# A change to a kernel

A Trainium2 kernel in raw Bass. Each change is traced through the code before it is run; then its result is given, and at the end why.

## The inputs

From the reference program:

~~~python
kernel_name = 'mk_gnn_ffn_d1_gnn_r8_0d09bc'
_drawn_inputs = setup_inputs
def setup_inputs(seed: int=0):
    np.random.seed(seed)
    _w = jnp.asarray
    def _rec_inputs():
        import jax
        import jax.numpy as jnp
        _gk = jax.random.key(seed)
        x = -0.000125 + 0.9999 * jax.random.normal(jax.random.fold_in(_gk, 1), (8192, 512), jnp.float32)
        src = jax.random.randint(jax.random.fold_in(_gk, 2), (131072,), 0, 8192, jnp.int32)
        dst = jax.random.randint(jax.random.fold_in(_gk, 3), (131072,), 0, 8192, jnp.int32)
        _o = jnp.argsort(dst, stable=True)
        src = src[_o]
        dst = dst[_o]
        edge_weight = jax.random.uniform(jax.random.fold_in(_gk, 12), (131072,), jnp.float32, 0.0, 0.999998)
        return (x, src, dst, edge_weight)
    x, src, dst, edge_weight = _rec_inputs()
    def _L0_gnn_setup():
        import jax, jax.numpy as jnp
        import numpy as np
        N_NODES = 8192
        N_EDGES = 65536
        FEAT_DIM = 512
        EMBED_DIM = 512
        key = jax.random.key(seed)
        k1, k2, k3, k4, k5 = jax.random.split(key, 5)
        x = jax.random.normal(k1, (N_NODES, FEAT_DIM), dtype=jnp.float32)
        limit = float(np.sqrt(6.0 / (EMBED_DIM + FEAT_DIM)))
        weight = jax.random.uniform(k2, (EMBED_DIM, FEAT_DIM), dtype=jnp.float32, minval=-limit, maxval=limit)
        row = jax.random.randint(k3, (N_EDGES,), 0, N_NODES, dtype=jnp.int64)
        col = jax.random.randint(k4, (N_EDGES,), 0, N_NODES, dtype=jnp.int64)
        vals = jax.random.uniform(k5, (N_EDGES,), dtype=jnp.float32)
        return {'x': x, 'weight': weight, 'row': row, 'col': col, 'vals': vals}
    _L0_gnn_all = _L0_gnn_setup()
    _L0_gnn_in = {k: v for k, v in _L0_gnn_all.items() if k in ('weight',)}
    del _L0_gnn_all
    def _L0_ffn_setup():
        import jax, jax.numpy as jnp
        import numpy as np
        MARK_AX = 0
        OP_MUL = 1
        OPCODE_BASE = 2
        ALU_LO, ALU_HI = (64, 80)
        AX_CARRY_LO, AX_CARRY_HI = (96, 112)
        OUTPUT_LO, OUTPUT_HI = (128, 144)
        NIB_A, NIB_B, RESULT, OP_START = (0, 1, 2, 3)
        GE_DIM = 160
        N_POS = 8
        N_LAYERS = 7
        OPCODE = 27
        def _decode_nibble(x16):
            return jnp.argmax(x16 > 0.5, axis=-1).astype(x16.dtype)
        key = jax.random.key(seed)
        k1, k2, k3 = jax.random.split(key, 3)
        x_bd = jax.random.uniform(k1, (4, 1024, 512), dtype=jnp.float32)
        W = jax.random.normal(k2, (N_LAYERS, GE_DIM, GE_DIM), dtype=jnp.float32) * 0.05
        b = jax.random.normal(k3, (N_LAYERS, GE_DIM), dtype=jnp.float32) * 0.01
        return {'x_bd': x_bd, 'W': W, 'b': b}
    _L0_ffn_all = _L0_ffn_setup()
    _L0_ffn_in = {k: v for k, v in _L0_ffn_all.items() if k in ('W', 'b')}
    del _L0_ffn_all
    return {'x': x, 'src': src, 'dst': dst, 'edge_weight': edge_weight, 'L0_gnn_weight': _L0_gnn_in['weight'], 'L0_ffn_W': _L0_ffn_in['W'], 'L0_ffn_b': _L0_ffn_in['b']}
def setup_inputs(seed=0):
    import zlib
    import numpy as np
    out = dict(_drawn_inputs(seed))
    spreads = {}
    factors = {}
    for name, (base, spread) in spreads.items():
        noise = np.random.default_rng([zlib.crc32(name.encode()), seed]).standard_normal(out[name].shape)
        drawn = base * np.exp(spread * noise) if base else spread * noise
        out[name] = jnp.asarray(drawn.astype(out[name].dtype))
    for name, factor in factors.items():
        out[name] = (out[name] * factor).astype(out[name].dtype)
    return out
~~~

## The kernel

This version passes the check below. Parts that the changes do not touch are left out, as marked.

~~~python
from contextlib import ExitStack
from itertools import chain, islice
import concourse.bass as bass
from concourse import mybir
F32 = mybir.dt.float32
I32 = mybir.dt.int32
I16 = mybir.dt.int16
BF16 = mybir.dt.bfloat16
ALU = mybir.AluOpType
ACT = mybir.ActivationFunctionType
AX_X = mybir.AxisListType.X
def gnn_ffn(nc, x, src, dst, edge_weight, gnn_w, ffn_w, ffn_b, x_blocks, out):
    P = 128
    N, D = x.shape
    E = src.shape[0]
    T = N // P
    KD = D // P
    PARTS = 4
    NC = E // (P * PARTS)
    NS = NC + T - 1
    NSP = NC + T
    AHEAD = 8
    MORE = 2 * AHEAD
    CH = PARTS * NC
# ... lines 25 to 31 stand in the diff
    XS = 8
    FILLED = 44
    SR = 8
    AGG = 4
    TURN_SLOTS = 6
    FFN_AT = STAGED_PARTS * NC + 64
    LOADS = 16
    FIRST_LOADS = 4
    LT = T // LOADS
    LAST_STEPS = 40
    L, G = ffn_w.shape[0], ffn_w.shape[1]
    GH = G // 2
# ... lines 44 to 46 left out
    QT = T // QUARTERS
    GS = 216
    PASSES = -(-QT * P // GS)
# ... lines 50 to 56 stand in the diff
    IN_A, IN_B, IN_OP, RESULT = 0, 1, 3 + 27, 2
    NIB0, OUT0 = 64, 128
    EPS = 1e-5
    MAGIC = float(3 << 22)
    assert N == 1 << KEY and 1 << QB == NC * P and NC + T < D and T == 64 and 32 * PARTS <= P
    def sort_slots():
        yield "pack", 0, 0
        for k in range(1, QB + 1):
            if k > 7:
                yield "turn", k, 0
# ... lines 67 to 73 stand in the diff
            if 7 < k < QB:
                yield "turn", k, 1
                for _ in range(TURN_SLOTS):
                    yield "rest", k, 1
                yield "turned", k, 1
                for j in reversed(range(7)):
                    yield "keys", k, j
# ... lines 81 to 83 left out
        for what in ("maxima", "counts", "rows"):
            yield what + " summed", 0, 0
            for _ in range(TURN_SLOTS):
                yield "rest", 0, 0
            yield what, 0, 0
    TURNS = 2 * (QB - 7) - 1
    SORT_SLOTS = list(sort_slots())
# ... lines 91 to 120 stand in the diff
    LAST = (PARTS - 1) * NS
    TURN_LAYER = [LAST + 20 + 20 * l for l in range(L - 2)]
    READ_LAYER = [at + 10 for at in TURN_LAYER]
    PREPARE = [LAST + NC + (h + 1) * QT for h in range(QUARTERS - 1)]
    RANK = [PREPARE[0] + 12, PREPARE[1] + 14]
    PLACE = [at + 14 for at in RANK]
    FIRST_HOTS = PLACE[0] + 1
# ... lines 128 to 135 stand in the diff
            return {"keys": 1.0, "weights": 0.9, "turned": 0.9, "flip": 0.4, "rest": 0.5}.get(what, 0.7)
        found = [0] * (PARTS * NS)
        for part in range(1, PARTS):
            shares = [share(what) for g, (what, _, _) in left if g == part]
            first, end = max(0, (part - 1) * NS - LAST_STEPS), part * NS - LAST_STEPS
            room, at = (end - first) / sum(shares), 0.0
# ... lines 142 to 146 left out
    with ctx:
        def sb(name, shape, dt=F32):
            return ctx.enter_context(nc.sbuf_tensor(name, shape, dt))
        def sem(name):
            return ctx.enter_context(nc.semaphore(name))
        h_dram = nc.dram_tensor("h_rows", [N, D], F32, kind="Internal").ap()
        EARLY = 2 * LH * 2 * GP + 4 * GP + 4 * 2 * GS
        AT_S = RING * D
        AT_EARLY = AT_S + SR * P
        AT_IOTA = AT_EARLY + EARLY
# ... lines 157 to 159 left out
        REGION = AT_TAB + NSP + NC + T
        rows = sb("rows", [P, T * D + REGION])
        x1 = rows[:, 0:T * D].rearrange("p (t f) -> p t f", f=D)
        region = rows[:, T * D:T * D + REGION]
        summed_dram = nc.dram_tensor("summed_rows", [(T - KEPT) * P, D], F32, kind="Internal").ap()
        def carver(start, end):
            at = [start]
            def carve(n, dt=F32):
                at[0] += n
                assert at[0] <= end, (at[0], end)
# ... lines 170 to 181 stand in the diff
        wide_ring = rows[:, KEPT * D:T * D + AT_S].rearrange("p (s f) -> p s f", s=WIDE)
        ring = region[:, 0:AT_S].rearrange("p (s f) -> p s f", s=RING)
        def ring_of(g):
            return (wide_ring, WIDE) if g < STAGED_PARTS else (ring, RING)
        spread = region[:, AT_S:AT_EARLY].rearrange("p (s n) -> p s n", s=SR)
        carve = carver(AT_EARLY, AT_IOTA)
# ... lines 188 to 199 left out
        carve = carver(AT_DATA, AT_SORT)
        parts = [(carve(NC, I32), carve(NC), carve(NC)) for _ in range(PARTS)]
        dst_i, src_f, weight = ([part[i] for part in parts] for i in range(3))
        carve = carver(AT_SORT, AT_TAB)
        keys = [carve(NC), carve(NC)]
# ... lines 205 to 209 left out
        carve = carver(AT_TAB, REGION)
# ... lines 211 to 213 left out
        carve = carver(0, AT_EARLY)
# ... lines 215 to 222 left out
        carve = carver(AT_SORT, AT_TAB)
# ... lines 224 to 226 left out
        carve = carver(AT_DATA, AT_DATA + 3 * (PARTS - 1) * NC)
# ... lines 228 to 247 left out
        iota_p = sb("iota_p", [P, P])
        ident = sb("ident", [P, P])
        before = sb("before", [P, P])
        ones = sb("ones", [P, P])
        part_i = sb("part_i", [P, 1], I32)
# ... lines 253 to 263 stand in the diff
        eps = sb("eps", [P, 1])
        x_sum = sb("x_sum", [P, T])
        x_sq = sb("x_sq", [P, T])
        x_neg = sb("x_neg", [P, T])
        x_sd = sb("x_sd", [P, T])
        x_rstd = sb("x_rstd", [P, T])
        all_sum, all_sq = x_sum, x_sq
        neg_mean = sb("neg_mean", [P, 1])
        rev = sb("rev", [P, 64])
        bias = sb("bias", [GP, 2, L - 1])
        fw_out = sb("fw_out", [GP, 2])
        b_out = sb("b_out", [1, 1])
        psum = ctx.enter_context(nc.psum_tensor("psum", [P, 8 * D], F32))
# ... lines 277 to 283 stand in the diff
            return bank(5 + 2 * (h % 2))[0:PIECES, 0:GS]
        spread_bank, out_bank = bank(6)[:, 0:GS], bank(4)[0:1, 0:2 * GS]
        def turned_layer(l):
            return bank(5 + l % 2)[0:GH, 0:2 * G]
        turned_keys = bank(KEY_BANK)[:, 0:NC]
        turned_weights = bank(WEIGHT_BANK)[:, 0:NC]
        counted = bank(WEIGHT_BANK)[:, NC:NC + T + 1]
        s_w = sem("w_loaded")
        s_edge = [[sem(f"{what}_loaded{g}") for what in ("src", "dst", "weight")] for g in range(PARTS)]
        s_x = [sem(f"x_loaded{i}") for i in range(LOADS)]
        s_const = sem("constants")
        s_v = sem("vector_steps")
# ... lines 296 to 303 stand in the diff
        s_tab = sem("parts_tabled")
        s_sum, s_wmean, s_wc = sem("row_sums"), sem("w_means"), sem("w_centred")
        s_wtr, s_wev = sem("w_transposed"), sem("w_evacuated")
        s_mean = sem("x_means_known")
# ... lines 308 to 314 stand in the diff
        s_free = sem("slots_free")
        s_fill = sem("late_rows_filled")
        s_near = sem("needed_rows_stored")
# ... lines 318 to 352 left out
        block = ctx.enter_context(nc.Block())
# ... lines 354 to 358 left out
        def ranges(g, i):
            first, last = max(0, i - NC + 1), min(T - 1, i)
            return ({"min_val": g * T + 1 + first, "max_val": g * T + 1 + last},
                    {"min_val": g * NC + 1 + i - last, "max_val": g * NC + 1 + i - first})
        def not_below_zero(eng, loaded, wanted):
            for of, to in zip(loaded, wanted):
                eng.reg_alu(to, of, 0, ALU.max)
# ... lines 366 to 382 stand in the diff
        def _(sp):
            def load_edges(g):
                for to, given, done_by in zip((src_f[g].bitcast(I32), dst_i[g], weight[g]), (src, dst, edge_weight), s_edge[g]):
                    sp.dma_start(to, given.rearrange("(g p t) -> g p t", g=PARTS, p=P)[g]).then_inc(done_by, 16)
            def load_x(i):
                n = T // LOADS
                sp.dma_start(x1[:, i * n:(i + 1) * n, :],
                             x[i * n * P:(i + 1) * n * P, :].rearrange("(t p) f -> p t f", p=P)).then_inc(s_x[i], 16)
            def load_pair(b):
                if b >= XS // 2:
                    sp.wait_ge(s_mm, 2 * b - XS + 2)
                elif 2 * b >= XS - KD:
                    sp.wait_ge(s_wtr, KD)
# ... lines 396 to 406 left out
            to_fill = iter(range(FILLED, T, 2))
            more_x, more_edges = iter(range(FIRST_LOADS, LOADS)), iter(range(1, PARTS))
            for n in range(T):
                if n >= FILLED:
                    sp.wait_ge(s_fill, 16 * ((n - FILLED) // 2 + 1))
                sp.wait_ge(s_hev, n + 1)
                sp.dma_start(h_dram[n * P:(n + 1) * P, :], h_out[:, n % 4, :]).then_inc(s_hst[n % 4], 16)
                if n % 2:
                    if n // 2 + XS // 2 < T // 2:
                        load_pair(n // 2 + XS // 2)
                    late = next(to_fill, None) if n >= 2 * (LOADS - FIRST_LOADS) else None
                    if late is not None:
                        sp.dma_start(h_dram[late * P:(late + 2) * P, :], x[late * P:(late + 2) * P, :]).then_inc(s_fill, 16)
                    continue
                i = next(more_x, None)
                if i is not None:
                    load_x(i)
                    continue
                g = next(more_edges, None)
                if g is not None:
                    load_edges(g)
            def load_ffn():
                sp.wait_ge(s_fz, 3)
                for k in range(OUTS):
                    sp.wait_ge(s_summed[k], 16 * len(range(k, STAGED_PARTS * (T - KEPT), OUTS)))
# ... lines 432 to 459 left out
            late = OUT0 + 32
            def store_hots(h):
                for k, (first, n) in enumerate(HOT_TILES):
                    if first // QT == h:
                        sp.wait_ge(s_hot, k + 1)
                        sp.dma_start(out_v[:, first:first + n, OUT0:late], x1[:, first:first + n, OUT0:late]).then_inc(s_out, 16)
            for h in range(QUARTERS):
                t = slice(h * QT, (h + 1) * QT)
                sp.wait_ge(s_y, (h + 1) * QT)
                sp.dma_start(out_v[:, t, late:D], x1[:, t, late:D]).then_inc(s_out, 16)
# ... lines 470 to 476 left out
            with sp.If_ne(go, 0):
                sp.wait_ge(r_added, 1)
                for h in range(QUARTERS):
                    t = slice(h * QT, (h + 1) * QT)
                    sp.dma_start(out_v[:, t, OUT0:late], x1[:, t, OUT0:late]).then_inc(r_out, 16)
# ... lines 482 to 484 left out
        def _(pool):
            pool.iota(iota_p[:, :], [[1, P]], base=0, channel_multiplier=0,
                      allow_small_or_imprecise_dtypes=True).then_inc(s_const, 1)
            pool.iota(part_i[:, :], [[0, 1]], base=0, channel_multiplier=1).then_inc(s_const, 1)
# ... lines 489 to 492 left out
            pool.affine_select(out=ident[:, :], in_=ones[:, :], compare_op=ALU.is_equal, fill=0.0, base=0,
                               pattern=[[1, P]], channel_multiplier=-1).then_inc(s_const, 1)
            pool.affine_select(out=before[:, :], in_=ones[:, :], compare_op=ALU.is_gt, fill=0.0, base=0,
# ... lines 496 to 501 stand in the diff
            def slot_free(c):
                g, i = divmod(c, NC)
                if held[0] != c // MORE:
                    pool.wait_ge(s_tab, g + 1)
                    pool.reg_load(ends, chunk_end[row_of(g), i // MORE * MORE:(i // MORE + 1) * MORE])
                    held[0] = c // MORE
                not_below_zero(pool, ends[i % MORE:i % MORE + 1], [ended])
                pool.wait_ge(s_done, ended)
# ... lines 510 to 516 stand in the diff
                    pool.sem_inc(s_near, 1)
            for c in range(CH):
                g, i = divmod(c, NC)
                into, n_slots = ring_of(g)
                at = WIDE - n_slots + (c + 1) % n_slots
                if at in holds:
                    slot_free(holds[at])
                holds[at] = c
                if c >= RING:
                    pool.wait_ge(s_gat[c % RING], 16 * (c // RING))
                if i == 0:
                    pool.wait_ge(s_index, g + 1)
# ... lines 529 to 535 stand in the diff
                        pool.wait_ge(s_hst[u], 16 * (T // 4))
                pool.indirect_dma_start(
                    into[:, (c + 1) % n_slots, :], None, h_dram,
                    bass.IndirectOffsetOnAxis(ap=dst_i[g][:, i:i + 1], axis=0),
                ).then_inc(s_gat[c % RING], 16)
            for h in range(QUARTERS):
                pool.wait_ge(s_mark, h + 1)
                for n in range(h * QT, (h + 1) * QT):
                    pool.tensor_scalar(x1[:, n, :], x1[:, n, :], gain[:, n:n + 1], shift[:, n:n + 1],
                                       ALU.mult, ALU.add).then_inc(s_y, 1)
        @block.scalar
        def _(act):
# ... lines 548 to 558 left out
            act.activation(w_sum[:, KD:2 * KD], w_sum[:, 0:KD], ACT.Copy, scale=-1.0 / D).then_inc(s_wmean, 1)
# ... lines 560 to 563 left out
            def x_sums(n):
                act.wait_ge(s_x[n // LT], 16)
# ... lines 566 to 573 left out
            def x_deviations(b):
                act.wait_ge(s_sum, sums[0])
                act.activation(x_sd[:, b * LT:(b + 1) * LT], x_sq[:, b * LT:(b + 1) * LT], ACT.Sqrt, bias=eps[:, 0:1],
                               scale=1.0 / D).then_inc(s_sd, 1)
            def w_out(k):
                act.wait_ge(s_wtr, k + 1)
                act.activation(wT[:, k, :], bank(k), ACT.Copy).then_inc(s_wev, 1)
            def h_rows_out(n):
                act.wait_ge(s_mm, n + 1)
                if n % LT == 0:
                    act.wait_ge(s_rstd, n // LT + 1)
# ... lines 585 to 603 stand in the diff
                        x_sums(n)
                        yield
                    x_means(b)
                    yield
                    for n in range(b * LT, (b + 1) * LT):
# ... lines 609 to 613 left out
            def some_statistics(units):
                for _ in range(units):
                    next(known, None)
            act.wait_ge(s_v, 1)
            for k in range(KD):
                w_out(k)
# ... lines 620 to 626 stand in the diff
                g, n = divmod(u, T)
                return g * OUTSIDE + n - KEPT if n >= KEPT else None
            def load_seed(k):
# ... lines 630 to 638 left out
            def seed(u):
# ... lines 640 to 646 left out
                act.activation(bank((u + 1) % AGG), given, ACT.Copy).then_inc(s_seed, 1)
# ... lines 648 to 652 left out
            def add_up(u, n):
                act.wait_ge(s_done, ended[0])
                k = outside(u)
                if k is not None and u // T < STAGED_PARTS:
                    if k >= OUTS:
                        act.wait_ge(s_summed[k % OUTS], 16 * (k // OUTS))
                    act.activation(summed_out[:, k % OUTS, :], bank((u + 1) % AGG), ACT.Copy).then_inc(s_agg, 1)
                else:
                    act.activation(x1[:, n, :], bank((u + 1) % AGG), ACT.Copy).then_inc(s_agg, 1)
# ... lines 662 to 668 left out
            def read_pack(h):
                act.wait_ge(s_pk, h + 1)
                act.activation(packed[:, h % 2, :], pack_bank(h), ACT.Copy).then_inc(s_pke, 1)
# ... lines 672 to 680 left out
            for u in range(PARTS * T):
# ... lines 682 to 690 left out
                else:
                    act.wait_ge(s_done, ended[0])
                    act.activation(x1[:, n, :], bank((u + 1) % AGG), ACT.Copy, accum_out=all_sum[:, n:n + 1]).then_inc(s_agg, 1)
# ... lines 694 to 697 left out
                if g == PARTS - 1:
# ... lines 699 to 701 left out
                    act.activation(neg_mean[:, :], all_sum[:, n:n + 1], ACT.Copy, scale=-1.0 / D).then_inc(s_ev, 1)
# ... lines 703 to 724 left out
            with act.If_ne(go, 0):
                for h in range(QUARTERS):
                    with act.Fori(1, PASSES) as m:
                        act.reg_load(go, active[0:1, h, bass.ds(m, 1)])
                        with act.If_ne(go, 0):
                            act.reg_add(passes, passes, 1)
                            act.wait_ge(r_pk, passes)
                            act.activation(packed[:, 0, :], pack_bank(0), ACT.Copy).then_inc(r_pke, 1)
# ... lines 733 to 739 left out
        def _(dve):
            steps = [0]
            def step(ins):
                steps[0] += 1
                ins.then_inc(s_v, 1)
                dve.wait_ge(s_v, steps[0])
            step(dve.memset(eps[:, :], EPS))
            dve.wait_ge(s_const, 2)
            dve.tensor_copy(part_f[:, :], part_i[:, :])
# ... lines 749 to 756 stand in the diff
                    return a.rearrange("p (b s d) -> p b s d", s=2, d=1 << (j if j < 7 else j - 7))
                def pairs(a, j):
                    return both(a, j)[:, :, 0, :], both(a, j)[:, :, 1, :]
                def single(a, j):
                    return a.rearrange("p (b d) -> p b d", d=1 << (j if j < 7 else j - 7))
                for what, k, j in SORT_SLOTS:
                    if what == "pack":
                        dve.wait_ge(s_edge[g][0], 16)
                        dve.tensor_scalar(keys[1].bitcast(I32), src_f[g].bitcast(I32), KEY, 0x3C000000,
                                          ALU.logical_shift_left, ALU.bitwise_or).then_inc(s_sort[g], 1)
                        dve.wait_ge(s_edge[g][1], 16)
                        dve.wait_ge(s_sort[g], 1)
                        dve.tensor_tensor(keys[0].bitcast(I32), keys[1].bitcast(I32), dst_i[g], ALU.bitwise_or
                                          ).then_inc(s_sort[g], 1)
# ... lines 771 to 779 stand in the diff
                        if k == 1:
                            v = a.rearrange("p (b q) -> p b q", q=4)[:, :, 2:4]
                            dve.tensor_scalar(v, v, -1.0, None, ALU.mult).then_inc(s_sort[g], 1)
                        elif k < 7:
                            u = 1 << (k - 1)
                            v = a.rearrange("p (b q) -> p b q", q=4 * u)[:, :, u:3 * u]
                            dve.tensor_scalar(v, v, -1.0, None, ALU.mult).then_inc(s_sort[g], 1)
                        elif k == 7:
                            v = a.rearrange("p (b s q) -> p b s q", s=2, q=64)
# ... lines 789 to 810 stand in the diff
                        dve.tensor_tensor(to_low, low, high, ALU.min).then_inc(s_sort[g], 1)
                        done += 3
# ... lines 813 to 818 stand in the diff
                                            both(weights_now, j)[:, :, ::-1, :]).then_inc(s_sort[g], 1)
                        done += 2
                        now = 1 - now
                        half = 1 - half
# ... lines 823 to 844 stand in the diff
                                          ).then_inc(s_index, 1)
                    elif what == "source":
                        src_i = keys[1 - now].bitcast(I32)
                        step(dve.tensor_scalar(src_i, keys[now].bitcast(I32), KEY, N - 1,
                                               ALU.logical_shift_right, ALU.bitwise_and))
                        dve.tensor_copy(src_f[g], src_i).then_inc(s_fin[g], 1)
                    elif what == "maxima":
# ... lines 852 to 871 left out
                    elif what == "rows":
# ... lines 873 to 876 left out
                        dve.scalar_tensor_tensor(chunk_end[r, :], turned_weights[r, :], float(g * NS + 1),
                                                 iota_n[r, 0:NC], ALU.add, ALU.add).then_inc(s_tab, 1)
# ... lines 879 to 882 left out
            def invert(b):
                dve.wait_ge(s_sd, b + 1)
                dve.reciprocal(x_rstd[:, b * LT:(b + 1) * LT], x_sd[:, b * LT:(b + 1) * LT]).then_inc(s_rstd, 1)
# ... lines 886 to 898 left out
            def build(g, i):
# ... lines 900 to 909 left out
                dve.scalar_tensor_tensor(spread[:, slot % SR, :], iota_n[:, bass.ds((tile - (g * T + 1)) * P, P)],
                                         src_f[g][:, bass.ds(chunk - (g * NC + 1), 1)],
                                         weight[g][:, bass.ds(chunk - (g * NC + 1), 1)].to_broadcast([P, P]),
                                         ALU.is_equal, ALU.mult).then_inc(s_op, 1)
# ... lines 914 to 919 left out
            def done(ins):
# ... lines 921 to 923 left out
            def prepare(h):
# ... lines 925 to 928 left out
                dve.tensor_scalar(all_mean[:, t], all_sum[:, t], 1.0 / D, None, ALU.mult).then_inc(s_gain, 1)
# ... lines 930 to 932 left out
                dve.tensor_scalar(gain[:, t], all_rstd[:, t], 1.0, None, ALU.add).then_inc(s_gain, 1)
# ... lines 934 to 944 left out
                dve.tensor_tensor(nib, nib, wide(all_rstd, 64), ALU.mult).then_inc(s_norm, 1)
# ... lines 946 to 977 left out
            def slot_hots(h):
                for i in range(QT):
                    last = hot_of_tile(h, i, slot_hot(h))
                    if i == QT - 1:
                        last.then_inc(s_hotf, 1)
# ... lines 983 to 1002 left out
            dve.wait_ge(s_mm, T)
            following = chain(second, *[sort_edges(g) for g in range(2, PARTS)])
            for at, slots in enumerate(slots_with_steps()):
# ... lines 1006 to 1010 left out
                if at == SR:
                    dve.wait_ge(s_sd, LOADS)
# ... lines 1013 to 1028 left out
            def pick(first, n, unread):
                for i in range(n):
                    last = dve.scalar_tensor_tensor(unread[:, i, :], iota_n[:, 1:GS + 1], slot_of[:, first + i:first + i + 1],
# ... lines 1032 to 1049 left out
            def add_hots(h):
                buffer, packs = ((1, 2), (0, 3), (0, 3), (1, 4))[h]
                dve.wait_ge(s_pk, packs)
                for k, (first, n) in enumerate(HOT_TILES):
                    if first // QT == h:
                        known_slots(first, n)
                        dve.wait_ge(s_sp, h + 1)
                        pick(first, n, two_hots[:, buffer]).then_inc(s_spe, 1)
                        dve.wait_ge(s_spe, k + 1)
                        nibble_hots(first, n, done)
                        dve.wait_ge(s_y, first + n)
                        add_pairs(first, n).then_inc(s_hot, 1)
                        dve.wait_ge(s_hot, k + 1)
            dve.wait_ge(s_done, PARTS * NS)
# ... lines 1064 to 1086 left out
            with dve.If_ne(go, 0):
                dve.wait_ge(s_out, 16 * (2 * QUARTERS + len(HOT_TILES)))
                for h in range(QUARTERS):
                    t = slice(h * QT, (h + 1) * QT)
                    with dve.Fori(1, PASSES) as m:
                        dve.reg_load(go, active[0:1, h, bass.ds(m, 1)])
                        with dve.If_ne(go, 0):
                            dve.reg_add(passes, passes, 1)
                            again(dve.tensor_scalar(slot_of[:, t], slot_of[:, t], -float(GS), None, ALU.add))
                            for i in range(QT):
                                last = hot_of_tile(h, i, two_hots[:, 0])
                            last.then_inc(r_hotf, 1)
# ... lines 1099 to 1108 left out
        def _(pe):
            pe.wait_ge(s_const, 5)
            def turn_w():
                pe.wait_ge(s_wc, KD)
                for k in range(KD):
                    for j in range(KD):
                        last = pe.transpose(bank(k)[:, j * P:(j + 1) * P], w_load[:, j, k * P:(k + 1) * P], ident[:, :])
                    last.then_inc(s_wtr, 1)
            def multiply(n):
                pe.wait_ge(s_xt[n // 2 % (XS // 2)], 16 * (n // XS + 1))
                if n < 4:
                    pe.wait_ge(s_wev, KD)
                else:
# ... lines 1122 to 1139 stand in the diff
                last.then_inc(s_turn_w[g], 1)
            def turn_maxima(g):
                steps, buffer = progress(TURNS)
                pe.wait_ge(s_sort[g], steps)
                for b in range(NC // P):
                    last = pe.transpose(bank(KEY_BANK)[:, b * P:(b + 1) * P], keys[buffer][:, b * P:(b + 1) * P], ident[:, :])
                last.then_inc(s_stair[g], 1)
            def sum_counts(g):
                pe.wait_ge(s_fin[g], 2)
                blocks = NC // P
# ... lines 1150 to 1152 left out
                for b in range(blocks):
                    last = pe.matmul(counted[0:T, T:T + 1], below[:, b * T:(b + 1) * T], ones[:, 0:1],
                                     start=(b == 0), stop=(b == blocks - 1))
                last.then_inc(s_stair[g], 1)
            def sum_rows(g):
                buffer = progress(TURNS)[1]
                pe.wait_ge(s_fin[g], 3)
                pe.matmul(turned_keys, ones[0:T, :], over[:, 0:NC], start=True, stop=True)
                pe.matmul(counted[:, 0:T], ones[0:T, :], over[:, NC:NSP], start=True, stop=True)
                pe.matmul(turned_weights, ones[0:T - 1, :], keys[1 - buffer][0:T - 1, :],
                          start=True, stop=True).then_inc(s_stair[g], 1)
            turned = [0] * PARTS
            def of_sort(g, what):
# ... lines 1166 to 1174 stand in the diff
                    sum_counts(g)
                elif what == "rows summed":
                    sum_rows(g)
# ... lines 1178 to 1186 stand in the diff
                    pe.wait_ge(s_fwe, l - 1)
                for d in range(2):
                    for e in range(2):
                        o = d * G + e * GH
                        last = pe.transpose(turned_layer(l)[:, o:o + GH], fw_load[:, e, l, d * GH:(d + 1) * GH],
                                            ident[0:GH, 0:GH])
                last.then_inc(s_fwt, 1)
# ... lines 1194 to 1202 left out
            def sum_pack(h, hots, into):
                for i in range(QT):
                    last = pe.matmul(into, f_in[:, h * QT + i, 0:PIECES], hots[:, i, :], start=(i == 0), stop=(i == QT - 1))
# ... lines 1206 to 1255 left out
            def first_layer(e, of_pass):
                for s in range(2):
                    last = pe.matmul(halves(0)[e][:, s * GS:(s + 1) * GS], fw_in[0:PIECES, s, half_rows[e]], packed[:, of_pass, :],
# ... lines 1259 to 1263 left out
            def last_layer():
                for d in range(2):
                    last = pe.matmul(out_bank, fw_out[:, d:d + 1], act_f[:, (L - 2) % 2, d, :],
# ... lines 1267 to 1284 left out
            pe.wait_ge(s_agg, PARTS * T)
            begin_pass(0)
            for h in range(QUARTERS):
                for l in range(L - 1):
                    if l:
                        for d in range(2):
                            pe.wait_ge(s_fa[d], h * (L - 1) + l)
                            for e in range(2):
                                last = layer(l, d, e)
                                if d == 1:
                                    last.then_inc(s_fs[e], 1)
# ... lines 1296 to 1316 left out
            with pe.If_ne(go, 0):
                for h in range(QUARTERS):
                    with pe.Fori(1, PASSES) as m:
                        pe.reg_load(go, active[0:1, h, bass.ds(m, 1)])
                        with pe.If_ne(go, 0):
# ... lines 1322 to 1327 left out
                            for l in range(1, L - 1):
                                pe.reg_add(layers, layers, 1)
                                for d in range(2):
                                    pe.wait_ge(r_fa[d], layers)
                                    for e in range(2):
                                        last = layer(l, d, e)
                                        if d == 1:
                                            last.then_inc(r_fs[e], 1)
# ... lines 1336 to 1342 left out
def kernel(**inputs):
# ... lines 1344 to 1354 left out
    blocks = _np.ascontiguousarray(_np.asarray(inputs["x"]).reshape(nodes // 128, 128, width // 128, 128).transpose(0, 3, 2, 1)
# ... lines 1356 to 1362 left out
~~~

## The check

Each version is built for the chip and then run in the instruction-level simulator with its race detector on. The run must end, and the outputs must be finite and agree with the reference within bounds. A version can fail by a data race, a semaphore race, a deadlock, NaN or inf, wrong values, a read of memory that it has not written, or a refusal by the build. The simulator fills memory that was never written with NaN and refuses most reads of bytes that still belong to an earlier tile. The race detector takes semaphore waits and drains, with what follows from them, as order. Queue order serves between TensorE's matmuls and transposes, except in the row-tile case below; on another engine it does not order a compute instruction's write after an earlier compute instruction's read, whatever the distance. It also counts as data races, when nothing orders them, two engines on one PSUM bank and 32-partition quadrant, reads included; two matmuls from different row tiles of one tiling mode into one bank and quadrant; and two Pool instructions in which different Q7 cores both read or both write the same 16 partitions, the cores being counted from each operand's start partition. A wait on an engine's compute instruction covers its earlier compute instructions. Most reads of SBUF or PSUM bytes last written under another tensor's name are refused, padding included.

## Change 1, to the kernel above

~~~diff
--- before.py
+++ after.py
@@ -25,7 +25,7 @@
     KEY = 13
     QB = (NC * P).bit_length() - 1
     RING = 10
-    KEPT = 32
+    KEPT = 4
     STAGED_PARTS = 2
     WIDE = T - KEPT + RING
     SEEDS, OUTS = 3, 3
@@ -50,7 +50,6 @@
     HOT_TILES = [(h * QT, QT) for h in range(QUARTERS - 1)] + [(T - QT, QT // 2), (T - QT // 2, QT // 2)]
     PIECES = 7
     RANK_BEHIND = (1, 1)
-    FAR_BEHIND = 2
     SPREAD_BEHIND = 1
     PACK_BEHIND = 3
     MARK_AX, OP_MUL, OPVAL = 0, 1, 2 + 27
@@ -67,7 +66,8 @@
                 for _ in range(TURN_SLOTS):
                     yield "rest", k, 0
                 yield "turned", k, 0
-            yield "flip", k, 0
+            if k <= 7:
+                yield "flip", k, 0
             for j in reversed(range(min(k, 7) if k <= 7 else 7, k) if k > 7 else range(k)):
                 yield "keys", k, j
                 yield "weights", k, j
@@ -91,30 +91,35 @@
     ON_TENSOR = ("turn", "maxima summed", "counts summed", "rows summed")
     assert sum(what == "turn" for what, _, _ in SORT_SLOTS) == TURNS
     assert sum(what == "weights" for what, _, _ in SORT_SLOTS) % 2 == 1
+    def flips_behind(k, j):
+        return k >= 7 and k < QB and j == 0
     def plan():
-        vector_times = {"pack": 6.0, "flip": 0.3, "keys": 0.65, "weights": 0.65, "turned": 1.9, "maxima": 2.5,
+        vector_times = {"pack": 6.7, "flip": 0.38, "keys": 0.6, "weights": 0.556, "turned": 0.0, "maxima": 2.5,
                         "counts": 2.0, "rows": 2.0, "index": 0.4, "source": 0.8}
-        turn, tile, start = 0.9, 3.43, 15.5
+        turn, of_block, back, start = 0.75, 0.8575, 0.8, 15.5
+        tile = KD * of_block
         vector, tensor, n, behind, inverts, b = 3.0, start, 0, [], [], 0
         end = start + T * tile + turn * (TURNS + 3)
         head, is_open = 0, False
         for g in range(2):
-            for at, (what, _, _) in enumerate(SORT_SLOTS):
+            for at, (what, k, j) in enumerate(SORT_SLOTS):
                 if g and vector > end - 12.0 and not is_open:
                     head = at
                     break
                 if what in ON_TENSOR:
-                    while n < T - 1 and tensor + tile / 2 < vector:
-                        tensor, n = tensor + tile, n + 1
+                    while n < KD * T - 2 and tensor + of_block / 2 < vector:
+                        tensor, n = tensor + of_block, n + 1
                     behind.append((n, g, what))
-                    vector = tensor = max(vector, tensor)
-                    vector, tensor = vector + turn, tensor + turn
+                    vector = max(vector, tensor) + back
+                    tensor = max(vector - back, tensor) + turn
                     is_open = True
                 elif what != "rest":
                     is_open = False
                 vector += vector_times.get(what, 0.0)
+                if what == "weights" and flips_behind(k, j):
+                    vector += 0.25
                 inverts.append(0)
-                while b < LOADS and (vector > start + (b * LT + 1) * tile or what in ON_TENSOR and b <= n // LT):
+                while b < LOADS and (vector > start + (b * LT + 1.7) * tile or what in ON_TENSOR and b <= n // (KD * LT)):
                     inverts[-1], b = inverts[-1] + 1, b + 1
         inverts[-1] += LOADS - b
         return behind, inverts, head
@@ -128,8 +133,7 @@
     FIRST_PACK = PARTS * NS - 6
     assert READ_LAYER[-1] < PREPARE[0] and PLACE[0] < RANK[1] and PLACE[1] < PARTS * NS
     assert FIRST_HOTS + QT // 2 < FIRST_PACK
-    BEHIND_TILE, INVERTS, HEAD = plan()
-    HEAD_TURNS = sum(what == "turn" for what, _, _ in SORT_SLOTS[:HEAD])
+    BEHIND_BLOCK, INVERTS, HEAD = plan()
     def slots_with_steps():
         left = [(g, slot) for g in range(1, PARTS) for slot in SORT_SLOTS[HEAD if g == 1 else 0:]]
         def share(what):
@@ -170,12 +174,11 @@
                 v = region[:, at[0] - n:at[0]]
                 return v if dt == F32 else v.bitcast(dt)
             return carve
-        carve = carver(0, AT_EARLY)
-        wT = carve(KD * D).rearrange("p (k f) -> p k f", k=KD)
-        all_xT = carve(XS * D)
+        all_xT = region[:, AT_S - XS * D:AT_S]
         xT = all_xT.rearrange("p (s k n) -> p s k n", s=XS, k=KD)
         w_load = all_xT[:, (XS - KD) * D:XS * D].rearrange("p (k f) -> p k f", k=KD)
-        carve = carver(AT_EARLY, AT_IOTA)
+        carve = carver(AT_S, AT_IOTA)
+        wT = carve(KD * D).rearrange("p (k f) -> p k f", k=KD)
         h_out = carve(4 * D).rearrange("p (s f) -> p s f", s=4)
         junk = carve(D).bitcast(BF16).rearrange("p (s f) -> p s f", s=2)
         far_f = carve(NC)
@@ -253,11 +256,12 @@
         part_f = sb("part_f", [P, 1])
         odd_i = sb("odd_i", [P, 1], I32)
         odd_sign = sb("odd_sign", [P, 2])
+        bits_i = sb("bits_i", [P, 8], I32)
+        signs = sb("signs", [P, 8])
         top_f = sb("top_f", [P, NC // P])
         top_i = sb("top_i", [P, NC // P], I32)
-        far_col = sb("far_col", [P, 1])
-        far_one = sb("far_one", [1, 2])
-        far_i = sb("far_i", [1, 2], I32)
+        far_one = sb("far_one", [1, 1])
+        far_i = sb("far_i", [1, 1], I32)
         m_col = sb("m_col", [T, 1])
         last_col = sb("last_col", [T, 1])
         w_sum = sb("w_sum", [P, 2 * KD])
@@ -277,7 +281,7 @@
         banks = psum[:, 0:AGG * D].rearrange("p (t f) -> p t f", t=AGG)
         def bank(i, n=1):
             return psum[:, i * D:(i + n) * D]
-        FAR_BANK, LOW_BANK, KEY_BANK, WEIGHT_BANK = 4, 4, 6, 7
+        LOW_BANK, KEY_BANK, WEIGHT_BANK = 4, 6, 7
         def ranks(h):
             return bank((7, 7, 6, 4)[h])[:, 0:QT + 1]
         def pack_bank(h):
@@ -296,8 +300,7 @@
         s_sort = [sem(f"sort_steps{g}") for g in range(PARTS)]
         s_turn_k = [sem(f"keys_turned_psum{g}") for g in range(PARTS)]
         s_turn_w = [sem(f"weights_turned_psum{g}") for g in range(PARTS)]
-        s_key_in = [sem(f"keys_turned{g}") for g in range(PARTS)]
-        s_wgt_in = [sem(f"weights_turned{g}") for g in range(PARTS)]
+        s_key_in = [sem(f"higher_keys_turned{g}") for g in range(PARTS)]
         s_index = sem("parts_indexed")
         s_fin = [sem(f"staircase_steps{g}") for g in range(PARTS)]
         s_stair = [sem(f"staircase_sums{g}") for g in range(PARTS)]
@@ -308,7 +311,8 @@
         s_sd, s_rstd = sem("x_deviations"), sem("x_deviations_inverted")
         s_xt = [sem(f"xT_loaded{j}") for j in range(XS // 2)]
         s_mm, s_hev = sem("multiplied"), sem("h_evacuated")
-        s_far, s_far_turned, s_far_known = sem("far_column"), sem("far_turned"), sem("far_known")
+        s_far_f = sem("far_rows_float")
+        s_far, s_far_known = sem("farthest_row_float"), sem("farthest_row_known")
         s_hst = [sem(f"h_stored{u}") for u in range(4)]
         s_gat = [sem(f"rows_gathered{k}") for k in range(RING)]
         s_landed = sem("chunks_landed")
@@ -366,17 +370,18 @@
         def row_of(g):
             return slice(32 * g, 32 * g + 1)
         SORT_STEPS = {"pack": 3, "flip": 1, "keys": 3, "weights": 2}
-        BY_SCALAR = (TURNS, HEAD_TURNS) + (0,) * (PARTS - 2)
+        def steps_of(what, k, j):
+            return SORT_STEPS.get(what, 0) + (what == "weights" and flips_behind(k, j))
         def weights_of(g):
             return other_weights, weight[g]
         def progress(turn):
             steps = turns = buffer = 0
-            for what, _, _ in SORT_SLOTS:
+            for what, k, j in SORT_SLOTS:
                 if what == "turn":
                     if turns == turn:
                         break
                     turns += 1
-                steps += SORT_STEPS.get(what, 0)
+                steps += steps_of(what, k, j)
                 buffer ^= what == "weights"
             return steps, buffer
         @block.sync
@@ -496,6 +501,12 @@
                                pattern=[[1, P]], channel_multiplier=-1).then_inc(s_const, 1)
             pool.iota(rev[:, :], [[0, 4], [-1, 16]], base=16, channel_multiplier=0,
                       allow_small_or_imprecise_dtypes=True).then_inc(s_const, 1)
+            pool.wait_ge(s_edge[0][1], 16)
+            pool.tensor_copy(far_f, dst_i[0]).then_inc(s_far_f, 1)
+            pool.wait_ge(s_far_f, 1)
+            pool.tensor_reduce(far_one[:, :], far_f, mybir.AxisListType.XYZWC, ALU.max).then_inc(s_far, 1)
+            pool.wait_ge(s_far, 1)
+            pool.tensor_copy(far_i[:, :], far_one[:, :]).then_inc(s_far_known, 1)
             ends = counters(pool, *[f"chunk_end{k}" for k in range(MORE)])
             ended, far_read, far = counters(pool, "chunk_ended", "rows_read", "rows_wanted")
             held, holds = [None], {}
@@ -510,7 +521,10 @@
                 pool.sem_inc(s_free, 1)
             def near_rows_stored():
                 pool.wait_ge(s_far_known, 1)
-                pool.reg_load(far_read, far_i[0:1, 1:2])
+                pool.reg_load(far_read, far_i[0:1, 0:1])
+                pool.reg_alu(far_read, far_read, 9, ALU.logical_shift_right)
+                pool.reg_alu(far_read, far_read, 16, ALU.mult)
+                pool.reg_alu(far_read, far_read, 16, ALU.add)
                 pool.reg_alu(far, far_read, 0, ALU.max)
                 for u in range(4):
                     pool.wait_ge(s_hst[u], far)
@@ -529,7 +543,7 @@
                 if c == 0:
                     pool.wait_ge(s_sd, LOADS)
                     near_rows_stored()
-                if c + 1 == T - KEPT:
+                if c + 1 == WIDE - XS:
                     pool.wait_ge(s_mm, T)
                 if c == NC:
                     for u in range(4):
@@ -585,19 +599,6 @@
                 if n >= 4:
                     act.wait_ge(s_hst[n % 4], 16 * (n // 4))
                 act.activation(h_out[:, n % 4, :], bank(n % 4), ACT.Copy, scale=x_rstd[:, n:n + 1]).then_inc(s_hev, 1)
-            turned_out = [0, 0]
-            def turn_out(g):
-                turn = turned_out[g]
-                turned_out[g] += 1
-                buffer = progress(turn)[1]
-                act.wait_ge(s_turn_k[g], turn + 1)
-                act.activation(keys[buffer], turned_keys, ACT.Copy).then_inc(s_key_in[g], 1)
-                act.wait_ge(s_turn_w[g], turn + 1)
-                act.activation(weights_of(g)[buffer], turned_weights, ACT.Copy).then_inc(s_wgt_in[g], 1)
-            def turns_out(n):
-                for tile, g, what in BEHIND_TILE:
-                    if tile == n and what == "turn":
-                        turn_out(g)
             def statistics():
                 for b in range(LOADS):
                     for n in range(b * LT, (b + 1) * LT):
@@ -620,7 +621,6 @@
             some_statistics(2 * LT + 2)
             for n in range(T):
                 h_rows_out(n)
-                turns_out(n)
                 some_statistics(4)
             OUTSIDE = T - KEPT
             def outside(u):
@@ -749,8 +749,23 @@
             step(dve.tensor_scalar(odd_i[:, :], part_i[:, :], 1, None, ALU.bitwise_and))
             step(dve.tensor_scalar(odd_sign[:, 1:2], odd_i[:, :], 2.0, -1.0, ALU.mult, ALU.add))
             step(dve.tensor_scalar(odd_sign[:, 0:1], odd_sign[:, 1:2], -1.0, None, ALU.mult))
+            for i in range(7):
+                last = dve.tensor_scalar(bits_i[:, i:i + 1], part_i[:, :], i, 1, ALU.logical_shift_right, ALU.bitwise_and)
+            step(last)
+            step(dve.tensor_scalar(signs[:, 0:7], bits_i[:, 0:7], -2.0, 1.0, ALU.mult, ALU.add))
+            dve.tensor_tensor(signs[:, 0:6], signs[:, 0:6], signs[:, 1:7], ALU.mult)
+            step(dve.tensor_scalar(signs[:, 7:8], signs[:, 6:7], -1.0, None, ALU.mult))
+            def flip_rows(k, a):
+                if k < 14:
+                    return dve.tensor_scalar(a, a, signs[:, k - 8:k - 7], None, ALU.mult)
+                blocks = a.rearrange("p (b n) -> p b n", n=P)
+                if k == 14:
+                    dve.tensor_scalar(blocks[:, 0::2, :], blocks[:, 0::2, :], signs[:, 6:7], None, ALU.mult)
+                    return dve.tensor_scalar(blocks[:, 1::2, :], blocks[:, 1::2, :], signs[:, 7:8], None, ALU.mult)
+                return dve.tensor_scalar(blocks[:, 1::2, :], blocks[:, 1::2, :], -1.0, None, ALU.mult)
             def sort_edges(g):
                 done = turns = now = half = 0
+                is_turned = False
                 weights = weights_of(g)
                 keys_now, weights_now = keys[0], weights[0]
                 def both(a, j):
@@ -771,9 +786,6 @@
                         dve.wait_ge(s_edge[g][2], 16)
                         dve.tensor_copy(weights_now, weight[g]).then_inc(s_sort[g], 1)
                         done += 3
-                        if g == 0:
-                            step(dve.tensor_copy(far_f, dst_i[g]))
-                            dve.tensor_reduce(far_col[:, :], far_f, AX_X, ALU.max).then_inc(s_far, 1)
                     elif what == "flip":
                         a = keys[now]
                         dve.wait_ge(s_sort[g], done)
@@ -789,22 +801,19 @@
                             dve.tensor_scalar(v[:, :, 0, :], v[:, :, 0, :], odd_sign[:, 0:1], None, ALU.mult)
                             dve.tensor_scalar(v[:, :, 1, :], v[:, :, 1, :], odd_sign[:, 1:2], None, ALU.mult
                                               ).then_inc(s_sort[g], 1)
-                        else:
-                            u = 1 << (k - 8)
-                            v = a.rearrange("p (b q) -> p b q", q=min(4 * u, NC))[:, :, u:min(3 * u, NC)]
-                            dve.tensor_scalar(v, v, -1.0, None, ALU.mult).then_inc(s_sort[g], 1)
                         done += 1
                         dve.wait_ge(s_sort[g], done)
                     elif what == "keys":
                         low, high = pairs(keys_now, j)
+                        if is_turned:
+                            low = pairs(turned_keys, j)[0]
+                        is_turned = False
                         to_low, to_high = pairs(keys[1 - now], j)
                         swap = single(swaps[half], j)
                         dve.wait_ge(s_sort[g], done - 1)
                         dve.tensor_tensor(swap, low, high, ALU.is_gt).then_inc(s_sort[g], 1)
-                        if turns > BY_SCALAR[g]:
+                        if turns:
                             dve.wait_ge(s_turn_w[g], turns)
-                        elif turns:
-                            dve.wait_ge(s_wgt_in[g], turns)
                         dve.wait_ge(s_sort[g], done)
                         dve.tensor_copy(weights[1 - now], weights_now).then_inc(s_sort[g], 1)
                         dve.wait_ge(s_sort[g], done + 1)
@@ -813,6 +822,10 @@
                     elif what == "weights":
                         dve.wait_ge(s_sort[g], done - 1)
                         dve.tensor_tensor(to_high, low, high, ALU.max).then_inc(s_sort[g], 1)
+                        if flips_behind(k, j):
+                            dve.wait_ge(s_sort[g], done + 1)
+                            flip_rows(k + 1, keys[1 - now]).then_inc(s_sort[g], 1)
+                            done += 1
                         dve.wait_ge(s_sort[g], done)
                         dve.copy_predicated(both(weights[1 - now], j),
                                             swap.unsqueeze(2).to_broadcast(both(weights_now, j).shape),
@@ -823,22 +836,11 @@
                         keys_now, weights_now = keys[now], weights[now]
                     elif what == "turned":
                         turns += 1
-                        if g == 0 and turns == FAR_BEHIND:
-                            dve.wait_ge(s_far_turned, 1)
-                            step(dve.tensor_reduce(far_one[:, 0:1], bank(FAR_BANK)[0:1, 0:P], AX_X, ALU.max))
-                            step(dve.tensor_copy(far_i[:, 0:1], far_one[:, 0:1]))
-                            step(dve.tensor_scalar(far_i[:, 1:2], far_i[:, 0:1], 9, T // 4 - 1,
-                                                   ALU.logical_shift_right, ALU.bitwise_and))
-                            step(dve.tensor_copy(far_one[:, 1:2], far_i[:, 1:2]))
-                            dve.tensor_scalar(far_i[:, 1:2], far_one[:, 1:2], 16.0, 16.0, ALU.mult, ALU.add
-                                              ).then_inc(s_far_known, 1)
-                        if turns <= BY_SCALAR[g]:
-                            dve.wait_ge(s_key_in[g], turns)
-                        else:
-                            weights_now = turned_weights
-                            dve.wait_ge(s_turn_k[g], turns)
-                            dve.tensor_copy(keys_now, turned_keys).then_inc(s_key_in[g], 1)
-                            dve.wait_ge(s_key_in[g], turns)
+                        weights_now, is_turned = turned_weights, True
+                        dve.wait_ge(s_turn_k[g], turns)
+                        first = 6 if j else k - 1
+                        dve.tensor_copy(pairs(keys_now, first)[1], pairs(turned_keys, first)[1]).then_inc(s_key_in[g], 1)
+                        dve.wait_ge(s_key_in[g], turns)
                     elif what == "index":
                         dve.wait_ge(s_sort[g], done)
                         dve.tensor_scalar(dst_i[g], keys[now].bitcast(I32), N - 1, None, ALU.bitwise_and
@@ -1122,18 +1124,18 @@
                     pe.wait_ge(s_hev, n - 3)
                 for k in range(KD):
                     last = pe.matmul(bank(n % 4), xT[:, n % XS, k, :], wT[:, k, :], start=(k == 0), stop=(k == KD - 1))
-                last.then_inc(s_mm, 1)
+                    if k == KD - 1:
+                        last.then_inc(s_mm, 1)
+                    for block, g, what in BEHIND_BLOCK:
+                        if block == KD * n + k:
+                            of_sort(g, what)
             def turn_edges(g, turn):
                 steps, buffer = progress(turn)
                 pe.wait_ge(s_sort[g], steps - 1)
-                if 0 < turn <= BY_SCALAR[g]:
-                    pe.wait_ge(s_key_in[g], turn)
                 for b in range(NC // P):
                     last = pe.transpose(bank(KEY_BANK)[:, b * P:(b + 1) * P], keys[buffer][:, b * P:(b + 1) * P], ident[:, :])
                 last.then_inc(s_turn_k[g], 1)
                 pe.wait_ge(s_sort[g], steps)
-                if 0 < turn <= BY_SCALAR[g]:
-                    pe.wait_ge(s_wgt_in[g], turn)
                 for b in range(NC // P):
                     last = pe.transpose(bank(WEIGHT_BANK)[:, b * P:(b + 1) * P],
                                         weights_of(g)[buffer][:, b * P:(b + 1) * P], ident[:, :])
@@ -1166,9 +1168,6 @@
                 if what == "turn":
                     turn_edges(g, turned[g])
                     turned[g] += 1
-                    if g == 0 and turned[g] == FAR_BEHIND - 1:
-                        pe.wait_ge(s_far, 1)
-                        pe.transpose(bank(FAR_BANK)[0:1, 0:P], far_col[:, :], ident[:, :]).then_inc(s_far_turned, 1)
                 elif what == "maxima summed":
                     turn_maxima(g)
                 elif what == "counts summed":
@@ -1178,9 +1177,6 @@
             turn_w()
             for n in range(T):
                 multiply(n)
-                for tile, g, what in BEHIND_TILE:
-                    if tile == n:
-                        of_sort(g, what)
             def turn_layer(l):
                 pe.wait_ge(s_fw, 32)
                 if l >= 2:
~~~

### Trace

1. Inventory, in order.
- Constants: `KEPT` 32 to 4, so `WIDE` = 64 - 4 + 10 = 70. `FAR_BEHIND` goes.
- `sort_slots`: "flip" only for k <= 7.
- `flips_behind` and `plan`: block granularity; `BEHIND_BLOCK` replaces `BEHIND_TILE`, and `HEAD_TURNS` goes.
- Carving: `all_xT` at the end of the ring; `wT`, `h_out`, `junk`, `far_f` from `AT_S`.
- New `bits_i`, `signs`; `far_one`, `far_i` become [1,1]; `far_col` and `FAR_BANK` go.
- Semaphores: `s_wgt_in`, `s_far_turned` go; `s_far_f` is new.
- `steps_of`, `progress`: count the extra flip.
- Pool: farthest-row copy, reduce and conversion of `dst_i[0]`; register arithmetic; the wait at `c + 1 == WIDE - XS`.
- ACT: `turn_out`, `turns_out` go.
- DVE: `signs`, `flip_rows`, low keys read from PSUM, flip in "weights", "turned" rewritten, far computation removed.
- PE: `of_sort` inside `multiply`; waits on `s_key_in`, `s_wgt_in` and the far transpose go.

2. Ring geometry. `rows[:, KEPT * D:T * D + AT_S]` spans 60*512 + 5120 = 35840 = 70*512 words, so the view divides. `all_xT` is the last 8 slots, 62 to 69. In parts 0 and 1 the gather of c writes slot (c + 1) % 70. Trip c = 0 writes slot 1, c = 60 writes slot 61, and c = 61 is the first to touch xT; there c + 1 = 62 = `WIDE - XS`, and `pool.wait_ge(s_mm, T)` precedes it. Slots 0 to 59 are x tiles, covered by `pool.wait_ge(s_sd, LOADS)`. This closes.

3. Do `wT` and the rest fit? They need 2048 + 2048 + 512 + 256 = 4864 words within 1024 + `EARLY`. `GP` and `LH` stand in omitted lines, so the carver's assert cannot be evaluated here. `spread` now overlies `wT`, but its DVE writer comes after `dve.wait_ge(s_mm, T)`.

4. Are the new flips the same signs? NC = 256, QB = 15. The old flip, in the turned layout, negated columns u to 3u of 4u, u = 1 << (k - 8): bit k-8 xor bit k-7. Before the turn those bits are partition bits, except bit 7, which is the block. `signs[:, k-8]` is s(k-8)*s(k-7) for k = 8 to 13. For k = 14, block 0 takes s6 and block 1 takes -s6. For k = 15, block 1 is negated. All match. The in-place product reads column i+1 when writing column i, in ascending order, and the following `step` covers it before `flip_rows` runs.

5. Counts around the flip. With `done` = d on entering "weights", max raises the count to d+1; `dve.wait_ge(s_sort[g], done + 1)` covers min and max; the flip raises it to d+2 and copy_predicated to d+3. `done` rises by 1 and 2. `steps_of` gives 3. PE's `steps - 1` before a (k, 0) turn therefore includes the flip, and before a (k, 1) turn includes max. For k = 14 two instructions flip, and the increment on the second covers the first.

6. Low keys from PSUM. "turned" copies only the high half, at pair distance `first`: k-1 for j = 0 and 6 for j = 1. The next "keys" slot has exactly j = k-1 or j = 6. Its `low` is bank 6, `high` is SBUF, so only one tensor input is in PSUM, as the PSUM page of the Trainium skill requires. `low` lives through max in "weights". PE rewrites bank 6 only after a later `steps - 1`, which is past that max. Bank 7 is rewritten after `steps`, past copy_predicated. Overwriting the high half of `keys_now` follows `s_turn_k`, so PE has finished reading it. No collision.

7. PE inside accumulation. Transposes go to banks 6 and 7 while the open group is in bank n % 4; the zero regions are separate. Last trips: block numbers stay at or below 254. Could the order deadlock? Inverts for b <= n // 16 are placed with the turn slot, before "turned". ACT no longer waits for turns, so `s_hev` depends only on `s_mm`, `s_rstd` and stores. `s_sd` for batch b needs about 2.5b tiles, fewer than 4b. No cycle shows.

8. Pool's farthest row. `pool.tensor_copy(far_f, dst_i[0]).then_inc(s_far_f, 1)` follows `s_edge[0][1]`. A wait stands before the cross-partition reduce, as the GPSIMD page of the Trainium skill demands between cores, and another before the conversion. The reduce over partitions is Pool work per that page. Register value: a farthest row of 2047 gives 3*16 + 16 = 64, four stores per `s_hst`, 16 tiles, 2048 rows. For 8191 it is 256, which each semaphore reaches.

9. Who writes `dst_i[0]` after that Pool read? The "index" slot on DVE: `dve.tensor_scalar(dst_i[g], keys[now].bitcast(I32), N - 1, ...).then_inc(s_index, 1)`, preceded only by `dve.wait_ge(s_sort[g], done)`. Formerly the copy into `far_f` was DVE's own, wrapped in `step`, so the read preceded the write. Does anything order Pool's new read before the DVE write?

10. Follow Pool's signals after the copy. `s_far_f` and `s_far` are waited on by Pool in the printed code; the removed PE wait was the old consumer of `s_far`. `s_far_known` is waited in `near_rows_stored`, on Pool. All `s_const` increments shown precede the copy, so a wait on them covers nothing of it. The next Pool signals are `s_near`, `s_free`, `s_gat` and `s_y`. At c = 0 Pool first does `pool.wait_ge(s_index, g + 1)`, which is satisfied by the very DVE write in question. So every later Pool signal comes after that write and cannot guard it.

11. Transitive paths: DVE before "index" for part 0 waits, beyond `s_const` and its own `s_v`, on `s_edge`, `s_wmean`, `s_sort`, `s_turn_k`, `s_turn_w`, `s_key_in` and `s_sd`. These come from SP's loads, DVE, PE and ACT; in the printed lines none of them waits on Pool beyond `s_const`. `s_edge[0][1]` orders both accesses after the load, not against each other. Although the sort takes long, time is not order. A Pool read and a DVE write of the same SBUF bytes stay unordered.

12. Weighing. The finding holds on every schedule: Pool's read of `dst_i[0]` against DVE's "index" write of it. The unformed carve total is possible but unproven. Omitted waits could still supply an order, though no Pool signal is available to carry one. The forecast is a data race report on `dst_i[0]`.

Verdict before the run: it fails with a data race (chance of passing: 20 in 100).

### Result

The version failed with a data race.

~~~text
RaceCondition: Single-core race (core 0)
WRITE(rows) without proper synchronization with prior op READ(rows) which is Pool instruction #13, but this WRITE is only synchronized with Pool instructions through #10.
Prior Instruction I-2427 :  PL TensorCopy wait:S[dst_loaded0]>=16 out=[dt.float32@rows_set+42496:[[51776, 128], [1, 256]]] in=[dt.int32@rows_set+47040:[[51776, 128], [1, 256]]]  update:S[far_rows_float]++1
Current Instruction I-14845 : DVE TensorScalarPtr wait:S[sort_steps0]>=583 out=[dt.int32@rows_set+47040:[[51776, 128], [1, 256]]] in=[dt.int32@rows_set+50368:[[51776, 128], [1, 256]], 8191] op0=AluOpType.bitwise_and reverse0=False op1=AluOpType.bypass reverse1=False apply_transpose=False is_tensor_scalar_addr=False is_scalar_tensor_tensor=False is_tensor_tensor_scan=False negate_second_output=False  update:S[parts_indexed]++1
~~~

## Trying a fix

Steps 9 to 11 found this: Pool instruction #13 reads `dst_i[0]` at offset 47040, and the "index" slot's `bitwise_and` overwrites it behind only `sort_steps0` >= 583, with Pool known through #10. DVE must also wait for `s_far_f`, the copy's own increment, for part 0.

~~~diff
--- before.py
+++ after.py
@@ -843,4 +843,6 @@
                         dve.wait_ge(s_key_in[g], turns)
                     elif what == "index":
+                        if g == 0:
+                            dve.wait_ge(s_far_f, 1)
                         dve.wait_ge(s_sort[g], done)
                         dve.tensor_scalar(dst_i[g], keys[now].bitcast(I32), N - 1, None, ALU.bitwise_and
~~~

The copy's increment makes its read complete before DVE overwrites `dst_i[0]`. The copy needs only the loaded edges and Pool's earlier constants, so the wait should close no cycle, and `s_far_f` stays at 1 for both waiters. Only part 0 is read this way. The remaining risk is a second fault hidden by this one, such as reuse of `far_f` or the enlarged ring, though Pool's later gathers follow `s_far_known`. Chance of passing: 83 in 100.

The patched version passed the check.

The run confirms the cause: with the DVE wait added, the race report is gone and no second fault appears; the patched version was not run on a chip. The patch cures the fault. The wait is on the copy's own increment, so it adds no more order than needed. It keeps the whole change and gives up only the freedom of the "index" write to precede Pool's copy.

## Why change 1 failed

Two engines run in parallel and are ordered only through semaphores, as the Trainium skill's architecture overview states; a write after another engine's read therefore needs a wait that the read's completion feeds. Before the change `step(dve.tensor_copy(far_f, dst_i[g]))` put the read on DVE itself and waited for it at once, so the "index" write needed nothing more.

On a chip the order is equally missing. Pool issues the copy soon after the load and the write comes after a whole sort, so the write overtaking it looks unlikely; whether it ever does is not run.

The trace in hindsight. Steps 9 to 11 decided it. Recounted: 60*512 + 5120 = 35840 = 70*512; slot 62 at c = 61; a count of 64 on each `s_hst` and 2048 rows for row 2047; 4864 words; the d+1, d+2, d+3 counts. All agree with the code.

One clause of step 12 is false: "no Pool signal is available to carry one". Pool raises `s_far_f`, `s_far` and `s_far_known` at or after the copy and before it waits on `s_index`, and the patched version waits on the first; what was missing was a DVE wait on any of them.

Step 7's "depends only on" is too narrow, since ACT also passes the statistics' `act.wait_ge(s_x[n // LT], 16)` between tiles; the forecast does not rest on it. Its question about deadlock is settled for this check: the patched version adds one DVE wait, leaves the change's order on PE and ACT as it was, and ran to its end.

Step 3 rested on left-out `GP` and `LH`; the build reached the race check, so the carve fitted. Step 11 rested on printed lines for its transitive paths, and the message's statement of how far DVE was synchronized with Pool confirms it.

To carry over. When a read moves to another engine, look for the next write of those bytes and check that its engine waits, directly or through the waits of other engines, on a semaphore that the moved read, a later compute instruction of the read's engine, or an explicit drain there, raises; the old same-engine wait no longer covers it.
